# A change to a kernel

A Trainium2 kernel in Tile. Each change is traced through the code before it is run; then its result is given, and at the end why.

## The inputs

The reference program's inputs, by name, type and shape:

~~~text
x: float32 [2708, 256]
adj: int32 [2708, 2708]
L0_gnn_W: float32 [256, 256]
L0_gnn_a: float32 [512]
L0_ffn_Wg: float32 [256, 8]
L0_ffn_bg: float32 [8]
L0_ffn_W1: float32 [8, 256, 1024]
L0_ffn_b1: float32 [8, 1024]
L0_ffn_W2: float32 [8, 1024, 256]
L0_ffn_b2: float32 [8, 256]
L1_gnn_W_gcn: float32 [255, 255]
L1_gnn_W_att: float32 [256, 256]
L1_gnn_a_att: float32 [512, 1]
L1_ffn_gate_w: float32 [256, 16]
L1_ffn_gate_b: float32 [16]
L1_ffn_w1: float32 [16, 256, 512]
L1_ffn_b1: float32 [16, 512]
L1_ffn_w2: float32 [16, 512, 256]
L1_ffn_b2: float32 [16, 256]
L1_ffn_gamma: float32 [256]
L1_ffn_beta: float32 [256]
~~~

## The kernel

This version passes the check below. Parts that the changes do not touch are left out, as marked.

~~~python
import math
from contextlib import ExitStack
import concourse.bass as bass
import concourse.tile as tile
from concourse import mybir
from concourse.masks import make_identity
from concourse._compat import with_exitstack
F32 = mybir.dt.float32
F32R = mybir.dt.float32r
F8 = mybir.dt.float8e4
BF16 = mybir.dt.bfloat16
ET = mybir.EngineType
LANDED = mybir.DependencyInfo(mybir.DependencyClass.Sync, mybir.DependencyReason.DATA)
I32 = mybir.dt.int32
AF = mybir.ActivationFunctionType
OP = mybir.AluOpType
AX = mybir.AxisListType
PSUM = bass.MemoryType.PSUM
DRAM = bass.MemoryType.DRAM
P = 128
LN_EPS = 1e-5
TINY = 2.0 ** -100
MIN_NORM = 1e-15
THETA_EPS = 2.0 ** -23
LEAST = math.acosh(1.0 + THETA_EPS)
LN_TABLE = "natural_log_exp_and_others"
TANH_TABLE = "exp_and_others"
class Turns:
    def __init__(self):
        self.now, self.due = 0, []
    def start(self, piece, after=0):
        self.due.append([self.now + after, piece])
    def step(self):
        for entry in list(self.due):
            if entry[0] <= self.now:
                wait = next(entry[1], None)
                if wait is None:
                    self.due.remove(entry)
                else:
                    entry[0] = self.now + wait
        self.now += 1
    def finish(self):
        while self.due:
            self.now = max(self.now, min(entry[0] for entry in self.due))
            self.step()
# ... lines 46 to 71 left out
):
    nc = tc.nc
    ctx.enter_context(tc.manual_schedule(engines={ET.PE, ET.Activation, ET.DVE, ET.SP}))
    N, D = x.shape
    DC = D // P
    T = -(-N // P)
    TF = N // P
    TAIL = N - TF * P
    assert D == 256 and 0 < TAIL < P and T == TF + 1
    tiles = [(t, P if t < TF else TAIL) for t in range(T)]
# ... lines 82 to 84 left out
    sixes = [tiles[k:k + 6] for k in range(0, T, 6)]
    W = T * P
    RW = D + 3
    const = ctx.enter_context(tc.tile_pool(name="const", bufs=1))
    row = ctx.enter_context(tc.tile_pool(name="row", bufs=2))
    sm = ctx.enter_context(tc.tile_pool(name="scalars", bufs=1))
    dram = ctx.enter_context(tc.tile_pool(name="dram", bufs=1, space=DRAM))
    stage = {}
    def psum_stage(**tags):
        if "scope" in stage:
            stage["scope"].close()
        stage["scope"] = ExitStack()
        stage["n"] = stage.get("n", 0) + 1
        stage["pool"] = stage["scope"].enter_context(
            tc.tile_pool(name=f"psum{stage['n']}", bufs=1, space=PSUM))
        stage["tags"] = tags
    ctx.callback(lambda: stage["scope"].close())
    def ps_tile(name, tag="wide", dtype=F32):
        return stage["pool"].tile([P, 2048 // mybir.dt.size(dtype)], dtype, name=name, tag=tag,
                                  bufs=stage["tags"][tag])
    def row_tile(name, bufs):
        return row.tile([P, D], F32, name=name, tag=name, bufs=bufs)
    psum_stage(wide=2, mt=2, acc=4)
    def broadcast_rows(name, src, offset, n, queue=nc.gpsimd, pool=const):
        tl = pool.tile([P, n], F32, name=name)
        queue.dma_start(
            tl, bass.AP(tensor=src.tensor, offset=src.offset + offset, ap=[[0, P], [1, n]])
        )
        return tl
    def rows_in_chunks(name, src, pool=const, queue=nc.gpsimd):
        tl = pool.tile([P, DC, src.shape[1]], F32, name=name)
        queue.dma_start(tl, src.rearrange("(c p) f -> p c f", p=P))
        return tl
    mask_scope = ctx.enter_context(ExitStack())
    mask_t = mask_scope.enter_context(tc.tile_pool(name="mask", bufs=1)).tile(
        [P, T, W], F8, name="mask_t")
    room_scope = ExitStack()
    rooms = [room_scope.enter_context(tc.tile_pool(name=f"room{k}", bufs=1)).tile(
        [P, 4096], F32, name=f"room{k}") for k in range(2)]
    a0_scope = ExitStack()
    a0_pool = a0_scope.enter_context(tc.tile_pool(name="a0", bufs=1))
    def adj_rows(i):
        return rooms[i % 2][:, :N].bitcast(I32)
    def mask_rows(i):
        return rooms[i % 2][:, N:N + N // 2].bitcast(BF16)
    def load_adj(i, r):
        nc.sync.dma_start(adj_rows(i)[:r], adj[i * P:i * P + r, :])
    x_all = a0_pool.tile([P, T, D], F32, name="x_all")
    LAG = 4
    def load_x(t0, t1):
        nc.sync.dma_start(
            x_all[:, t0:t1, :], x[t0 * P:t1 * P, :].rearrange("(t p) d -> p t d", p=P)
        )
    def z_tile(name):
        return a0_pool.tile([P, 2 * P], F32, name=name, tag="z", bufs=LAG + 3)
# ... lines 140 to 153 left out
    ident = const.tile([P, P], F32, name="ident")
    make_identity(nc, ident)
    def filled(name, value, cols=1, dtype=F32, pool=const):
        tl = pool.tile([P, cols], dtype, name=name)
        nc.gpsimd.memset(tl, value)
        return tl
    def counted(name, pattern, base, step, cols, dtype=F32):
        tl = const.tile([P, cols], dtype, name=name)
        nc.gpsimd.iota(tl, pattern=pattern, base=base, channel_multiplier=step,
                       allow_small_or_imprecise_dtypes=True)
        return tl
    eps, x_total = filled("eps", LN_EPS), filled("x_total", 0.0, D, pool=a0_pool)
    nc.scalar.preload_act_table_set(LN_TABLE)
    w0_t = a0_pool.tile([P, DC, D + 3], F32, name="w0_t")
    for c in range(DC):
        ps = ps_tile("w0_ps")
# ... lines 170 to 174 left out
    def score_weights():
        raw = a0_pool.tile([P, DC, 2], F32, name="raw")
        for c in range(DC):
            for k in range(2):
                junk = row_tile("junk", 4)
                nc.vector.scalar_tensor_tensor(
                    junk, w0_t[:, c, :D], 1.0, a0[k], op0=OP.mult, op1=OP.mult,
                    accum_out=raw[:, c, k:k + 1])
        for k, (which, coef) in enumerate(((1, 0.2), (1, 0.8), (0, 0.8))):
            nc.scalar.activation(w0_t[:, :, D + k], raw[:, :, which], AF.Copy, scale=coef)
    count = [0]
    def stat(n, dtype=F32):
        count[0] += 1
        small = n <= 24
        return sm.tile([P, 24 if small else 48], dtype, name=f"stat{count[0]}",
                       tag="stat" if small else "stat_w", bufs=44 if small else 8)[:, :n]
    def kept(name, fill=None, cols=T):
        tl = sm.tile([P, cols], F32, name=name)
        if fill is not None:
            nc.gpsimd.memset(tl, fill)
        return tl
    def ts(a, s1, op0, s2=None, op1=None, dtype=F32):
        o = stat(a.shape[1], dtype)
        if op1 is None:
            nc.vector.tensor_scalar(o, a, s1, None, op0=op0)
        else:
            nc.vector.tensor_scalar(o, a, s1, s2, op0=op0, op1=op1)
        return o
    def tt(a, b, op, o=None):
        o = stat(a.shape[1]) if o is None else o
        nc.vector.tensor_tensor(o, a, b, op)
        return o
    def sts(a, s, op0, b, op1, o=None):
        o = stat(a.shape[1]) if o is None else o
        nc.vector.scalar_tensor_tensor(o, a, s, b, op0=op0, op1=op1)
        return o
    def recip(a):
        o = stat(a.shape[1])
        nc.vector.reciprocal(o, a)
        return o
    def newton(v, y, plus=0.0, o=None):
        h = sts(sts(v, plus, OP.add, y, OP.mult), -0.5, OP.mult, y, OP.mult)
        return sts(h, 1.5, OP.add, y, OP.mult, o)
    def rsqrt(v, o=None):
        shifted = ts(v.bitcast(I32), 1, OP.logical_shift_right, dtype=I32)
        y = ts(shifted, -1.0, OP.mult, float(0x5F3759DF), OP.add, dtype=I32).bitcast(F32)
        for _ in range(2):
            y = newton(v, y)
        return newton(v, y, o=o)
# ... lines 224 to 237 left out
    class Norm:
        def __init__(self, name):
            self.mv = kept(f"mv_{name}", 1.0, cols=2 * T).rearrange("p (t k) -> p t k", k=2)
            self.rstd = kept(f"rstd_{name}")
        def stats(self, src, t, r):
            st = row.tile([P, 6], F32, name="bn")
            nc.vector.bn_stats(st[:r], src)
            nc.vector.bn_aggr(self.mv[:r, t, :], st[:r])
        def root(self, group):
            lo, n = group[0][0], len(group)
            o = self.rstd[:, lo:lo + n]
            nc.scalar.activation(o, self.mv[:, lo:lo + n, 1], AF.Ln, bias=eps)
            nc.scalar.activation(o, o, AF.Exp, scale=-0.5)
        def mend(self, group):
            lo, n = group[0][0], len(group)
            o = self.rstd[:, lo:lo + n]
            newton(self.mv[:, lo:lo + n, 1], o, LN_EPS, o)
        def apply(self, dst, src, t, r):
            nc.vector.tensor_scalar(dst, src, self.mv[:r, t, 0:1], self.rstd[:r, t:t + 1],
                                    op0=OP.subtract, op1=OP.mult)
        def shift(self, group):
            lo, n = group[0][0], len(group)
            return sts(self.mv[:, lo:lo + n, 0], -1.0, OP.mult, self.rstd[:, lo:lo + n], OP.mult)
        def apply_s(self, dst, src, t, r, shift):
            nc.scalar.activation(dst, src, AF.Identity, scale=self.rstd[:r, t:t + 1], bias=shift[:r])
    ln_a0 = Norm("a0")
    def turn_rows(src, r, ps=None):
        if ps is None:
            ps = ps_tile("tr_ps")[:, :D].rearrange("p (c n) -> p c n", n=P)
        for c in range(DC):
            nc.tensor.transpose(ps[:, c, :r], src[:, c * P:(c + 1) * P], ident[:r, :r])
        return ps[:, :, :r]
    def project(ps, lhsT, w, r):
        for c in range(DC):
            nc.tensor.matmul(ps, lhsT[:, c, :r], w[:, c, :], start=(c == 0), stop=(c == DC - 1))
# ... lines 273 to 275 left out
    ident_bf = const.tile([P, P], BF16, name="ident_bf")
# ... lines 277 to 284 left out
    w1x = const.tile([P, DC, 2 * D], F32, name="w1x")
# ... lines 286 to 294 left out
    of_32 = const.tile([P, 1], F32, name="of_32")
# ... lines 296 to 298 left out
    def blocks_of(E):
        return (2 * N - E) // P + E
    def sums_d(name, zero=False):
        t = dram.tile([N + P, D], F32, name=name)
        if zero:
            nc.sync.dma_start(t[:TF * P, :].rearrange("(t p) d -> p t d", p=P),
                              nobody[:, :D].unsqueeze(1).to_broadcast([P, TF, D]))
            nc.sync.dma_start(t[TF * P:N, :], nobody[:TAIL, :D])
        nc.sync.dma_start(t[N:, :], nobody[:, :D])
        return t
    class Router:
        def __init__(self, layer, E, groups, w_gate, b_gate):
            self.w_gate, self.b_gate, self.E, self.layer = w_gate, b_gate, E, layer
            self.blocks = NB = blocks_of(E)
            self.rows_d = dram.tile([NB * P, RW], F32, name=f"rows_d{layer}")
            self.logits = sm.tile([P, T, E], F32, name=f"logits{layer}")
            nc.gpsimd.memset(self.logits, 0.0)
            self.hot = sm.tile([P, T, 2, E], BF16, name=f"hot{layer}")
            self.place = sm.tile([P, T, 2], I32, name=f"place{layer}")
            self.tail = sm.tile([P, T, 3], F32, name=f"tail{layer}")
# ... lines 319 to 322 left out
            self.ends = sm.tile([P, len(groups), E], F32, name=f"ends{layer}")
            nc.gpsimd.memset(self.ends, 2.0 ** 22)
            self.groups, self.xt, self.ps, self.rows, self.moves = groups, {}, {}, {}, []
        def fill(self, lo=0, hi=None):
            hi = self.blocks if hi is None else min(hi, self.blocks)
            nc.sync.dma_start(self.rows_d[lo * P:hi * P, :].rearrange("(b p) d -> p b d", p=P),
                              nobody.unsqueeze(1).to_broadcast([P, hi - lo, RW]))
        def turn(self, two):
            ps = ps_tile("tr_ps").rearrange("p (t c n) -> p t c n", c=DC, n=P)
            for q, (t, r) in enumerate(two):
                turn_rows(self.rows[t][:r, :D], r, ps[:, q])
            self.xt[two[0][0]] = ps
        def evict(self, two):
            ps = self.xt.pop(two[0][0])
            xt = row.tile([P, 2, DC, P], F32, name="xts", bufs=2)
            if two[1][1] == P:
                nc.scalar.copy(xt, ps)
            else:
                for q, (t, r) in enumerate(two):
                    nc.scalar.copy(xt[:, q, :, :r], ps[:, q, :, :r])
            for q, (t, r) in enumerate(two):
                self.xt[t] = xt[:, q]
        def gate(self, two):
            ps = ps_tile("gate_ps")[:, :2 * self.E].rearrange("p (t e) -> p t e", e=self.E)
            for q, (t, r) in enumerate(two):
                project(ps[:r, q], self.xt.pop(t), self.w_gate, r)
            self.ps[two[0][0]] = ps
        def take(self, two):
            ps = self.ps.pop(two[0][0])
            for q, (t, r) in enumerate(two):
                nc.vector.tensor_tensor(self.logits[:r, t, :], ps[:r, q], self.b_gate[:r], OP.add)
        def scratch(self, n):
            return row_tile("junk", 4)[:, :n * self.E]
        def pick(self, group, k):
            E, lo, n = self.E, group[0][0], len(group)
            hi = lo + n
            def tiled(v):
                return v.rearrange("p (t e) -> p t e", e=E)
            order = rank[E].unsqueeze(1).to_broadcast([P, n, E])
            seen = self.logits[:, lo:hi]
            if k == 0:
                self.top, first = stat(n), self.tail[:, lo:hi, 1]
                top = self.top
            else:
                rest = tiled(self.scratch(n))
                nc.vector.scalar_tensor_tensor(rest, self.hot[:, lo:hi, 0], -3e38, seen,
                                               op0=OP.mult, op1=OP.add)
                seen, top, first = rest, stat(n), stat(n)
            nc.vector.tensor_reduce(top, seen, AX.X, OP.max)
            at = tiled(self.scratch(n))
            nc.vector.tensor_tensor(at, seen, top.unsqueeze(2).to_broadcast([P, n, E]), OP.is_equal)
            nc.vector.tensor_tensor(at, at, order, OP.mult)
            nc.vector.tensor_reduce(first, at, AX.X, OP.max)
            if group[-1][1] < P:
                nc.vector.tensor_tensor(first, first, valid[:, lo:hi], OP.mult)
            nc.vector.tensor_tensor(self.hot[:, lo:hi, k], order,
                                    first.unsqueeze(2).to_broadcast([P, n, E]), OP.is_equal)
            if k == 1:
                nc.vector.tensor_tensor(self.tail[:, lo:hi, 2], self.top, top, OP.subtract)
                for t, r in group:
                    nc.gpsimd.tensor_copy(self.rows[t][:r, D:], self.tail[:r, t])
        def rank(self, group):
            E, lo, n = self.E, group[0][0], len(group)
            hot = self.hot[:, lo:lo + n]
            bank = ps_tile("rank_ps")
            ps = bank[:, :2 * n * E].rearrange("p (t k e) -> p t k e", k=2, e=E)
            sums = bank[:, 256:256 + E]
            nc.tensor.matmul(ps, tri, hot, start=True, stop=False)
            nc.tensor.matmul(ps[:, :, 1], ones_bf, hot[:, :, 0], start=False, stop=n == 1)
            for q in range(n - 1):
                m = 2 * (n - 1 - q)
                for k in range(2):
                    nc.tensor.matmul(ps[:, q + 1:].rearrange("p t k e -> p (t k) e"), ones_bf,
                                     hot[:, q, k].unsqueeze(1).to_broadcast([P, m, E]),
                                     start=False, stop=q == n - 2 and k == 1)
            for q in range(n):
                for k in range(2):
                    nc.tensor.matmul(sums, ones_bf, hot[:, q, k], start=q + k == 0,
                                     stop=q == n - 1 and k == 1)
            self.ps[lo] = ps, sums
        def number(self, group):
            E, lo, n, g = self.E, group[0][0], len(group), self.groups.index(group)
            ps, sums = self.ps.pop(lo)
            hot = self.hot[:, lo:lo + n].rearrange("p t k e -> p (t k) e")
            ps = ps.rearrange("p t k e -> p (t k) e")
            v = nc.vector
            def small(name, dtype=F32):
                return row.tile([P, E], dtype, name=name, tag=f"{name}{E}", bufs=2)
            def wide(a):
                return a.unsqueeze(1).to_broadcast([P, 2 * n, E])
            over, pages, ends = small("over"), small("pages", I32), self.ends[:, g]
            v.tensor_tensor(over, sums, self.room, OP.subtract)
            v.tensor_scalar(pages, over, 0.0, P - 1.0, op0=OP.max, op1=OP.add)
            v.tensor_scalar(pages, pages, 7, 7, op0=OP.logical_shift_right,
                            op1=OP.logical_shift_left)
            v.tensor_tensor_scan(ends, pages, pages, self.ends[:, g - 1, E - 1:] if g else 0.0,
                                 op0=OP.add, op1=OP.bypass)
            jump = small("jump")
            v.tensor_tensor(jump, ends, pages, OP.subtract)
            v.tensor_tensor(jump, jump, self.page, OP.subtract)
            at = self.scratch(2 * n).rearrange("p (t e) -> p t e", e=E)
            past = self.scratch(2 * n).rearrange("p (t e) -> p t e", e=E)
            v.tensor_tensor(past, ps, wide(self.room), OP.is_ge)
            v.tensor_tensor(at, ps, wide(self.next), OP.add)
            v.tensor_tensor(past, past, wide(jump), OP.mult)
            v.tensor_tensor(at, at, past, OP.add)
            v.tensor_tensor(at, at, hot, OP.mult)
            with nc.allow_low_precision(reason="whole numbers below 2 ** 24"):
                v.tensor_reduce(self.place[:, lo:lo + n].rearrange("p t k -> p (t k)"), at, AX.X,
                                OP.add)
            v.copy_predicated(self.page, pages, ends)
            v.tensor_tensor(self.room, pages, over, OP.subtract)
            v.tensor_tensor(self.next, self.page, self.room, OP.subtract)
            for t, r in group:
                for k in range(2):
                    ins = nc.gpsimd.indirect_dma_start(
                        out=self.rows_d[:, :], in_=self.rows[t][:r], in_offset=None,
                        out_offset=bass.IndirectOffsetOnAxis(ap=self.place[:r, t, k:k + 1],
                                                             axis=0))
                    for other in self.moves:
                        tc.declare_no_dep(ins.ins, other, reason="every row has its place")
                    self.moves.append(ins.ins)
                del self.rows[t]
        def whose(self, name):
            NB, E, G = self.blocks, self.E, len(self.groups)
            whole, each = stat(1), stat(1)
            junk = row.tile([P, G * E], F32, name="ended", tag=f"ended{E}", bufs=1)
# ... lines 450 to 460 left out
    def parts_of(name, b2):
        E = b2.shape[0]
        whole = [a0_pool.tile([P, D], F32, name="xn", bufs=4) for _ in range(2)]
        part = [a0_pool.tile([P, D], F32, name="xt", bufs=3)[:, :P].bitcast(BF16) for _ in range(3)]
# ... lines 465 to 472 left out
        res = const.tile([P, D], BF16, name=name)
# ... lines 474 to 477 left out
    class Experts:
        def __init__(self, layer, router, w1, b1, w2, func, sums, rooms):
            self.layer, self.router, self.w1, self.w2 = layer, router, w1, w2
            self.func, self.sums, self.b1 = func, sums, b1
            _, _, self.F = w1.shape
            self.FC, self.NB = self.F // P, router.blocks
            self.rooms, self.rows = [], {}
            for room in rooms:
                self.add_room(room)
        def add_room(self, room):
            n = DC * self.F
            self.rooms.append((room[:, :n].rearrange("p (c f) -> p c f", f=self.F),
                               room[:, n:].rearrange("p (c d) -> p c d", d=D)))
        def table(self, ps, name, pool):
            tl = pool.tile([1, self.NB], I32, name=f"{name}{self.layer}")
            nc.scalar.copy(tl, ps[:1])
            return tl
        def choose(self, b, table):
            self.e = nc.values_load(table[0:1, b:b + 1], engines=[ET.SP], min_val=0,
                                    max_val=self.router.E - 1)
        def load_w1(self, b):
            nc.sync.dma_start(self.rooms[b % len(self.rooms)][0], self.w1[bass.ds(self.e, 1)].rearrange(
                "o (c p) f -> p (o c) f", p=P))
        def load_w2(self, b):
            nc.sync.dma_start(self.rooms[b % len(self.rooms)][1], self.w2[bass.ds(self.e, 1)].rearrange(
                "o (c p) d -> p (o c) d", p=P))
        def load_first(self, pool):
            table = self.table(self.router.whose("early_ps"), "early", pool)
            for b in range(2):
                self.choose(b, table)
                self.load_w1(b)
                self.load_w2(b)
        def fetch(self, b):
            xg = self.pool.tile([P, RW], F32, name="xg", bufs=8)
            ins = nc.sync.dma_start(xg, self.router.rows_d[b * P:(b + 1) * P, :])
            for other in self.router.moves:
                tc.add_manual_dep(ins.ins, other.name, LANDED, reason="any group's row")
            self.rows[b] = xg
        def tables(self):
            NB, plan = self.NB, self.pool
            ps = self.router.whose("whose_ps")
            self.whose = self.table(ps, "whose", plan)
            hot = plan.tile([P, NB], F32, name=f"hot_e{self.layer}")
            nc.vector.tensor_scalar(hot, ps, of_32, None, op0=OP.is_equal)
            self.hot = plan.tile([P, NB], BF16, name=f"hot_b{self.layer}")
            nc.gpsimd.tensor_copy(self.hot, hot)
            self.mine = plan.tile([P, NB], F32, name=f"mine{self.layer}")
            nc.vector.tensor_scalar(self.mine, ps, -1.0, float(self.router.E), op0=OP.mult,
                                    op1=OP.add)
            self.bias = plan.tile([P, self.FC, NB], F32, name=f"bias{self.layer}")
            for f in range(self.FC):
                ps = ps_tile("bias_ps")
                nc.tensor.matmul(ps[:, :NB], self.b1_rows[:, f * P:(f + 1) * P], hot[:self.router.E],
                                 start=True, stop=True)
                nc.scalar.copy(self.bias[:, f, :], ps[:, :NB])
        def turn(self, b):
            xt = self.pool.tile([P, DC, P], F32, name="xg_t", bufs=2)
            nc.scalar.copy(xt, turn_rows(self.rows[b][:, :D], P))
            return xt
        def weigh(self, b):
            xg = self.rows[b]
            side, w = (self.pool.tile([P, 1], F32, name=nm, bufs=3) for nm in ("side", "w"))
            nc.vector.tensor_scalar(side, xg[:, D + 1:D + 2], self.mine[:, b:b + 1], -0.5,
                                    op0=OP.is_equal, op1=OP.add)
            nc.scalar.activation(w, xg[:, D + 2:D + 3], AF.Tanh, scale=side)
            return w
        def hidden(self, b, xt):
            ht = self.pool.tile([P, self.FC, P], F32, name="ht", bufs=2)
            w1_b = self.rooms[b % len(self.rooms)][0]
            for f in range(self.FC):
                ps = ps_tile("hid_ps")
                for c in range(DC):
                    nc.tensor.matmul(ps[:, :P], w1_b[:, c, f * P:(f + 1) * P], xt[:, c, :],
                                     start=(c == 0), stop=(c == DC - 1))
                nc.scalar.activation(ht[:, f, :], ps[:, :P], self.func,
                                     bias=self.bias[:, f, b:b + 1])
            return ht
        def outputs(self, b, ht, w):
            ps = ps_tile("out_ps", "acc")
            nc.tensor.matmul(ps[:, :D], self.hot[:96, b:b + 1].to_broadcast([96, P]),
                             b2_parts[self.layer][:96],
                             start=True, stop=False)
            for f in range(self.FC):
                nc.tensor.matmul(ps[:, :D], ht[:, f, :], self.rooms[b % len(self.rooms)][1][:, f, :],
                                 start=False, stop=(f == self.FC - 1))
            nc.vector.tensor_scalar(w, w, 0.5, 0.5, op0=OP.mult, op1=OP.add)
            yo = self.pool.tile([P, D], F32, name="yo", bufs=4)
            nc.vector.tensor_scalar(yo, ps[:, :D], w, None, op0=OP.mult)
            nc.gpsimd.indirect_dma_start(
                out=self.sums[b % len(self.sums)][:, :], in_=yo, in_offset=None,
                out_offset=bass.IndirectOffsetOnAxis(ap=self.rows.pop(b)[:, D:D + 1].bitcast(I32),
                                                     axis=0), compute_op=OP.add)
        def run(self, pool, aside=lambda: None, beside=lambda b: None):
            self.pool = pool
            self.add_room(pool.tile([P, 2 * DC * self.F], F32, name="room2"))
            self.b1_rows = pool.tile(list(self.b1.shape), F32, name=f"b1_{self.layer}")
            nc.sync.dma_start(self.b1_rows, self.b1)
            for b in range(5):
                self.fetch(b)
            self.tables()
            aside()
            xts, late = {0: self.turn(0)}, None
            for b in range(self.NB):
                if b + 2 < self.NB:
                    self.choose(b + 2, self.whose)
                    self.load_w1(b + 2)
                ht = self.hidden(b, xts.pop(b))
                if b + 1 < self.NB:
                    xts[b + 1] = self.turn(b + 1)
                if late is not None:
                    self.outputs(*late)
                if b + 2 < self.NB:
                    self.load_w2(b + 2)
                if b + 5 < self.NB:
                    self.fetch(b + 5)
                late = (b, ht, self.weigh(b))
                beside(b)
            self.outputs(*late)
    router0 = Router(0, E0, pairs, wg0, bg0)
    ln_f0 = Norm("f0")
    g_all = a0_pool.tile([P, T, D + 3], F32, name="g_all0")
    e_bc = a0_pool.tile([P, W], F32, name="e_bc")
    nc.gpsimd.memset(g_all[:, TF, D:], 0.0)
    nc.gpsimd.memset(g_all[:, TF, D:D + 1], TINY)
    KT = TAIL + 1
    xts, accs, zs, mts = {}, {}, {}, {}
    def front(t, r):
        xn = a0_pool.tile([P, D], F32, name="xn", bufs=4)
# ... lines 606 to 608 left out
        ps = turn_rows(xn[:r], r)
        yield 1
        xt = a0_pool.tile([P, D], F32, name="xt", bufs=3).rearrange("p (c n) -> p c n", n=P)
        nc.scalar.copy(xt[:, :, :r], ps)
        yield 1
        ps = ps_tile("h_ps", "acc")
        project(ps[:r, :D + 3], xt, w0_t, r)
        yield 1 if t < TF else 2
        nc.scalar.activation(g_all[:r, t, D:], ps[:r, D:D + 3], AF.Exp)
        nc.scalar.activation(g_all[:r, t, :D], ps[:r, :D], AF.Copy, scale=g_all[:r, t, D:D + 1])
# ... lines 619 to 621 left out
    def front_mean():
        ps = ps_tile("total_ps", "acc")[:, :DC * 32].rearrange("p (c n) -> p c n", n=32)
        for c in range(DC):
            nc.tensor.matmul(ps[:, c], x_total[:, c * P:(c + 1) * P], ones_f, start=True, stop=True)
        total = a0_pool.tile([P, DC, 32], F32, name="total")
        yield 1
        nc.scalar.copy(total, ps)
        yield 1
        mean = ps_tile("mean_ps", "acc")
        project(mean[:32, :D], total, w0_t[:, :, :D], 32)
        yield 1
        nc.scalar.activation(g_all[:32, TF, :D], mean[:32, :D], AF.Copy, scale=TINY / N)
    def front_spread(pair):
        ps = ps_tile("e_ps", "acc")
        for k, (t, r) in enumerate(pair):
            nc.tensor.transpose(ps[:, k * P:k * P + r],
                                g_all[:r, t, D + 2:D + 3].to_broadcast([r, P]), ident[:r, :r])
        yield 1
        lo = pair[0][0] * P
        n = (len(pair) - 1) * P + pair[-1][1]
        nc.vector.tensor_copy(e_bc[:, lo:lo + n], ps[:, :n])
    def mask_turn(i, r, part):
        ps = ps_tile("mt_ps", "mt", BF16).rearrange("p (c n) -> p c n", n=P)
        for k, (c, w) in enumerate(tiles[8 * part:8 * part + 8]):
            nc.tensor.transpose(ps[:w, k, :r], mask_rows(i)[:r, c * P:c * P + w], ident_bf[:r, :r])
        mts[i, part] = ps
    def mask_keep(i, r, part):
        ps, cs = mts.pop((i, part)), tiles[8 * part:8 * part + 8]
        full = sum(w == P for _, w in cs)
        lo = cs[0][0]
        nc.scalar.copy(mask_t[:, lo:lo + full, i * P:i * P + r], ps[:, :full, :r],
                       saturate=False)
        if full < len(cs):
            nc.scalar.copy(mask_t[:TAIL, TF, i * P:i * P + r], ps[:TAIL, full, :r], saturate=False)
    def mask_tile(i, r, first, turn, keep):
        nc.vector.tensor_scalar(mask_rows(i)[:r], adj_rows(i)[:r], 0.0, None, op0=OP.is_gt)
        if i + 2 < T:
            load_adj(*tiles[i + 2])
        yield first
        for part in range(3):
            mask_turn(i, r, part)
            yield keep
            mask_keep(i, r, part)
            yield turn - keep
    def weigh(pair, j):
        k = P if j < TF else KT
        lo, n = pair[0][0] * P, (len(pair) - 1) * P + pair[-1][1]
        zr = a0_pool.tile([P, 2 * P], F32, name="zr", bufs=3)
        nc.scalar.activation(zr[:k, :n], e_bc[:k, lo:lo + n], AF.Relu, bias=minus_one[:k],
                             scale=g_all[:k, j, D + 1:D + 2])
        z = z_tile("z")
        nc.vector.scalar_tensor_tensor(z[:k, :n], zr[:k, :n], 1.0, mask_t[:k, j, lo:lo + n],
                                       op0=OP.add, op1=OP.mult)
        zs[pair[0][0], j] = z
    def gather(pair, j):
        k = P if j < TF else KT
        z = zs.pop((pair[0][0], j))
        for q, (i, r) in enumerate(pair):
            if j == 0:
                accs[i] = ps_tile("att_ps", "acc")
            nc.tensor.matmul(accs[i][:r, :D + 1], z[:k, q * P:q * P + r], g_all[:k, j, :D + 1],
                             start=(j == 0), stop=(j == TF))
    def close0(pair, ahead, behind):
        for i, r in pair:
            ps = accs.pop(i)
            ri = row.tile([P, 1], F32, name="rinv")
# ... lines 688 to 697 left out
        for t, r in pair:
            router0.rows[t] = a0_pool.tile([P, RW], F32, name="xr", bufs=6)
# ... lines 700 to 718 left out
    experts0 = Experts(0, router0, L0_ffn_W1, L0_ffn_b1, L0_ffn_W2, AF.Gelu, sums0, rooms)
    def mask_first(k):
        yield from mask_tile(*tiles[k], 1, 2, 1)
# ... lines 722 to 726 left out
    def read_tile():
        group = next(g for g in firsts if g[0][0] <= read <= g[-1][0])
        ln_a0.stats(x_all[:group[read - group[0][0]][1], read, :], *group[read - group[0][0]])
        if read == group[-1][0]:
            turns.start(deviations(group))
    def deviations(group):
        ln_a0.root(group)
        yield 1
        ln_a0.mend(group)
    START = T - 1
    for step in range(START + T * len(pairs)):
        for _ in range(fills.get(step, 0)):
# ... lines 739 to 746 left out
        if step < T:
            turns.start(front(*tiles[step]))
        if step == T:
            turns.start(front_mean())
        if step == START:
            sums0 += [sums_d(f"sums0_{k}", zero=k == 1) for k in range(2)]
        if step >= START:
            k, j = divmod(step - START, T)
            weigh(pairs[k], j)
            late.append((pairs[k], j))
            if len(late) > LAG:
                gather(*late.pop(0))
            if j == LAG - 1 and k > 0:
                turns.start(close0(pairs[k - 1], LAG, 3), 3)
            if k + 1 < len(pairs) and j in (0, 11):
                nxt = pairs[k + 1]
                if j // 11 < len(nxt):
                    turns.start(mask_tile(*nxt[j // 11], 4, 4, 3))
            if j == 8 and k in (1, 2):
                b2_parts.append(parts_of(f"b2_{k - 1}", (L0_ffn_b2, L1_ffn_b2)[k - 1]))
            if k == len(pairs) - 1 and j == 14:
                experts0.load_first(sm)
        turns.step()
    for last in late:
        gather(*last)
    turns.start(close0(pairs[-1], 0, 0))
    turns.finish()
    a0_scope.close()
    psum_stage(wide=5, acc=3)
    def load_combined(pool):
        w_gcn = pool.tile([P, DC, D], F32, name="w_gcn")
        w_gcn_t = pool.tile([P, DC, D], F32, name="w_gcn_t")
        att_x = pool.tile([P, DC, D + 1], F32, name="att_x")
        nc.gpsimd.memset(w_gcn, 0.0)
        nc.sync.dma_start(w_gcn[1:P, 0, 1:], L1_gnn_W_gcn[0:P - 1, :])
        nc.sync.dma_start(w_gcn[:, 1, 1:], L1_gnn_W_gcn[P - 1:D - 1, :])
        nc.sync.dma_start(att_x[:, :, :D], L1_gnn_W_att.rearrange("(c p) f -> p c f", p=P))
        a1_j = broadcast_rows("a1_j", L1_gnn_a_att, D, D, nc.sync, pool)
        return w_gcn, w_gcn_t, att_x, a1_j
    def combine_weights(w_gcn, w_gcn_t, att_x, a1_j):
        for c in range(DC):
            junk = row_tile("junk", 4)
            nc.vector.scalar_tensor_tensor(junk, att_x[:, c, :D], 1.0, a1_j, op0=OP.mult,
                                           op1=OP.mult, accum_out=att_x[:, c, D:])
            nc.gpsimd.tensor_copy(w1x[:, c, :D - 1], w_gcn[:, c, 1:])
            ps = ps_tile("w1_ps")
            for o in range(DC):
                nc.tensor.transpose(ps[:, o * P:(o + 1) * P], w_gcn[:, o, c * P:(c + 1) * P],
                                    ident)
            nc.scalar.copy(w_gcn_t[:, c, :], ps[:, :D])
        for c in range(DC):
            ps = ps_tile("w1_ps")
            for m in range(DC):
                nc.tensor.matmul(ps[:, :D + 1], w_gcn_t[:, m, c * P:(c + 1) * P],
                                 att_x[:, m, :], start=(m == 0), stop=(m == DC - 1))
            nc.scalar.copy(w1x[:, c, D - 1:], ps[:, :D + 1])
    with tc.tile_pool(name="experts0", bufs=1) as pool:
        l1_weights = load_combined(pool)
        experts0.run(pool, lambda: combine_weights(*l1_weights))
    room_scope.close()
    stage.pop("scope").close()
    acc_scope = ExitStack()
    acc_pool = acc_scope.enter_context(tc.tile_pool(name="psum_acc", bufs=1, space=PSUM))
    def acc_tile():
        return acc_pool.tile([P, 512], F32, name="att_ps", tag="acc", bufs=3)
    psum_stage(tr=2, u=3)
    side = mask_scope.enter_context(tc.tile_pool(name="side", bufs=1))
    h_all = side.tile([P, T, D + 1], F32, name="h_all1")
    nc.gpsimd.memset(h_all[:, TF, :], 0.0)
    att_scope = ExitStack()
    att = att_scope.enter_context(tc.tile_pool(name="att1", bufs=1))
    halves = [att.tile([P, T, D + 2], F32R, name=f"half{k}") for k in range(2)]
# ... lines 819 to 821 left out
    HALF = T // 2
    wide_masks = {}
    def widen(i, part):
        m = att.tile([P, HALF, P], F32R, name="wide_mask", bufs=4)
        src = mask_t[:, part * HALF:(part + 1) * HALF, i * P:(i + 1) * P]
        if part:
            nc.gpsimd.tensor_copy(m, src)
        else:
            nc.scalar.copy(m, src)
        wide_masks[i, part] = m
    ln_a1 = Norm("a1")
    c0, scale, p_all, p_scale = kept("c0", 1.0), kept("scale"), kept("p_all"), kept("p_scale")
    norms = kept("norms", 1.0, 2 * T).rearrange("p (k t) -> p k t", k=2)
    def fetch_rows(tl, src, group):
        full = [t for t, r in group if r == P]
        if full:
            lo = full[0] * P
            nc.sync.dma_start(tl[:, :len(full)], src[lo:lo + len(full) * P, :].rearrange(
                "(t p) d -> p t d", p=P))
        if len(full) < len(group):
            nc.sync.dma_start(tl[:TAIL, len(full)], src[TF * P:N, :])
    x_d = dram.tile([N, D], F32, name="x_d")
    def keep_rows(src, pair):
        if pair[1][1] == P:
            lo = pair[0][0] * P
            nc.sync.dma_start(x_d[lo:lo + 2 * P, :].rearrange("(t p) d -> p t d", p=P), src)
        else:
            for q, (t, r) in enumerate(pair):
                nc.sync.dma_start(x_d[t * P:t * P + r, :], src[:r, q])
    def project1(pair):
        xa = h_all[:, pair[0][0]:pair[0][0] + 2, :D]
        xb = side.tile([P, 2, D], F32, name="xp", bufs=4)
# ... lines 854 to 856 left out
        if pair[1][1] == P:
            nc.gpsimd.tensor_tensor(xa, xa, xb, OP.add)
        else:
            for q, (t, r) in enumerate(pair):
                nc.gpsimd.tensor_tensor(xa[:r, q], xa[:r, q], xb[:r, q], OP.add)
        yield 1
        keep_rows(xa, pair)
        for q, (t, r) in enumerate(pair):
            ln_a1.stats(xa[:r, q], t, r)
        yield 1
# ... lines 867 to 869 left out
        xp = [side.tile([P, RW], F32, name="xr", bufs=14)[:, :D] for _ in pair]
# ... lines 871 to 873 left out
        ps = ps_tile("tr_ps", "tr").rearrange("p (t c n) -> p t c n", c=DC, n=P)
# ... lines 875 to 878 left out
        xt = row.tile([P, 2, DC, P], F32, name="xts", bufs=2)
# ... lines 880 to 897 left out
    def minus(v):
        nc.vector.tensor_scalar(v[..., 1:], v[..., :1].bitcast(F32), -1.0, None, op0=OP.mult)
    def factors1(lo, n):
# ... lines 901 to 914 left out
        part = sts(wx, LEAST, OP.max, recip(ts(wx, MIN_NORM, OP.max)), OP.mult)
# ... lines 916 to 925 left out
        if hi == T:
# ... lines 927 to 932 left out
            for half in last:
                minus(half[:32])
    def split(t, r, src, by):
        nc.scalar.activation(halves[0][:r, t, :D], src, AF.Copy, scale=by)
        nc.vector.scalar_tensor_tensor(halves[1][:r, t, :D], src, by,
                                       halves[0][:r, t, :D].bitcast(F32),
                                       op0=OP.mult, op1=OP.subtract)
    def split_h(lo, hi):
        for t, r in tiles[lo:hi]:
            split(t, r, h_all[:r, t, :D], p_scale[:r, t:t + 1])
    def sum_up(i, j):
        k = P if j < TF else KT
        if i not in accs:
            accs[i] = acc_tile()
        for half_k in halves:
            nc.tensor.matmul(accs[i][:, :D + 2], wide_masks[i, j // HALF][:k, j % HALF, :],
                             half_k[:k, j, :], start=(j == 0 and half_k is halves[0]),
                             stop=(j == TF and half_k is halves[1]))
    def add_h(mean, lo, hi):
        for t, r in tiles[lo:hi]:
            nc.tensor.matmul(mean[:32, :D], scale[:r, t:t + 1].to_broadcast([r, 32]),
                             h_all[:r, t, :D], start=t == 0, stop=t == TF)
# ... lines 955 to 957 left out
    FIRST = 12
    for k in range(len(pairs) + 11):
        if k < len(pairs):
            turns.start(project1(pairs[k]))
        turns.step()
# ... lines 963 to 971 left out
    turns.finish()
    psum_stage(wide=5)
    mean = ps_tile("mean_ps")
    for j in range(FIRST):
        for i in range(2):
# ... lines 977 to 989 left out
    emb_sq, sig_sq = kept("emb_sq", 1.0), kept("sig_sq", 32.0)
    router1 = Router(1, E1, sixes, wg1, bg1)
    router1.fill()
    sums1 = [sums_d(f"sums1_{k}", zero=k == 1) for k in range(2)]
    x1 = emb
    ln_f1, ln_y = Norm("f1"), Norm("y")
    def finish1(t, r):
        ps = accs.pop(t)
        inv = row.tile([P, 2], F32, name="inv")
        nc.vector.reciprocal(inv[:r], ps[:r, D:D + 2])
        ri, ni = inv[:, :1], inv[:, 1:]
        lo, ex = (side.tile([P, D], F32, name=nm, bufs=2) for nm in ("lo", "ex"))
# ... lines 1002 to 1010 left out
        nc.scalar.activation(ex[:r, 1:], emb[:r, t, 1:], AF.Square, accum_out=emb_sq[:r, t:t + 1])
        group = next((g for g in sixes if g[-1][0] == t), None)
        if group is not None:
            turns.start(points1(group), 1)
    def log_of(w):
        bits = ts(w.bitcast(I32), 2.0 ** -23 * math.log(2.0), OP.mult,
                  -(127 - 0.043) * math.log(2.0), OP.add)
        for _ in range(2):
            e = stat(w.shape[1])
            nc.scalar.activation(e, bits, AF.Exp)
            yield 2
            part = tt(tt(w, e, OP.subtract), recip(tt(w, e, OP.add)), OP.mult)
            bits = sts(part, 2.0, OP.mult, bits, OP.add)
            yield 1
        return bits
    def points1(group):
        lo, n = group[0][0], len(group)
        hi = lo + n
        xq = []
        for k in range(0, n, 2):
            xp = side.tile([P, 2, D], F32, name="xp", bufs=4)
            fetch_rows(xp, x_d, group[k:k + 2])
            xq += [xp[:, 0], xp[:, 1]]
        sq = emb_sq[:, lo:hi]
        v = stat(2 * n)
# ... lines 1036 to 1043 left out
        inward = ts(inward, 0.5, OP.mult)
        yield 1
        for q, (t, r) in enumerate(group):
            nc.scalar.activation(emb[:r, t, 1:], emb[:r, t, 1:], AF.Tanh, scale=inward[:r, q:q + 1])
            nc.scalar.activation(row_tile("junk", 4)[:r, 1:], emb[:r, t, 1:], AF.Square, scale=0.5,
                                 bias=half[:r], accum_out=sig_sq[:r, t:t + 1])
            yield 1
        yield 1
        y = rsqrt(sig_sq[:, lo:hi])
        s_n, e = tt(sig_sq[:, lo:hi], y, OP.mult), stat(n)
        nc.scalar.activation(e, s_n, AF.Exp)
        yield 1
        ie = recip(e)
        out_half = sts(tt(e, ie, OP.subtract), 0.25, OP.mult, y, OP.mult)
        cosh = ts(tt(e, ie, OP.add), 0.5, OP.mult)
        for q, (t, r) in enumerate(group):
            by = out_half[:r, q:q + 1]
            nc.gpsimd.tensor_scalar(xq[q][:r, 1:], xq[q][:r, 1:], by, None, op0=OP.add)
            nc.gpsimd.tensor_scalar(x1[:r, t, 0:1], xq[q][:r, 0:1], cosh[:r, q:q + 1], None,
                                    op0=OP.add)
        yield 2
        for q, (t, r) in enumerate(group):
            nc.vector.scalar_tensor_tensor(x1[:r, t, 1:], emb[:r, t, 1:], out_half[:r, q:q + 1],
                                           xq[q][:r, 1:], op0=OP.mult, op1=OP.add)
            ln_f1.stats(x1[:r, t, :], t, r)
            yield 1
        dev = ln_f1.rstd[:, lo:hi]
        rsqrt(ts(ln_f1.mv[:, lo:hi, 1], LN_EPS, OP.add), dev)
        shift = ln_f1.shift(group)
        yield 1
        for q, (t, r) in enumerate(group):
            router1.rows[t] = side.tile([P, RW], F32, name="xr", bufs=14)
            ln_f1.apply_s(router1.rows[t][:r, :D], x1[:r, t, :], t, r, shift[:, q:q + 1])
            nc.sync.dma_start(sums1[0][t * P:t * P + r, :], router1.rows[t][:r, :D])
            if q % 2:
                turns.start(logits1(group[q - 1:q + 1]), 4)
                yield 1
        yield 11
        router1.pick(group, 0)
        yield 1
        router1.pick(group, 1)
        yield 8
        router1.rank(group)
        yield 3
        router1.number(group)
    def logits1(two):
        router1.turn(two)
        yield 2
        router1.evict(two)
        yield 2
        router1.gate(two)
        yield 2
        router1.take(two)
    for i in range(2, T):
        for part in range(4):
            for j in range(T * part // 4, T * (part + 1) // 4):
                sum_up(i, j)
            if i == 2 and part == 0:
                for old in range(2):
                    turns.start(finish1(*tiles[old]), old)
            if part == 0 and i + 1 < T:
                widen(i + 1, 0)
                widen(i + 1, 1)
            turns.step()
        turns.start(finish1(*tiles[i]))
    att_scope.close()
    rooms1 = [ctx.enter_context(tc.tile_pool(name=f"room1_{k}", bufs=1)).tile(
        [P, 2048], F32, name=f"room1_{k}") for k in range(2)]
    experts1 = Experts(1, router1, L1_ffn_w1, L1_ffn_b1, L1_ffn_w2, AF.Relu, sums1, rooms1)
    experts1.load_first(sm)
    turns.finish()
    stage.pop("scope").close()
    acc_scope.close()
    psum_stage(wide=5, acc=3)
    gamma_beta = ctx.enter_context(tc.tile_pool(name="gamma_beta", bufs=1))
    gamma = broadcast_rows("gamma", L1_ffn_gamma, 0, D, pool=gamma_beta)
    beta = broadcast_rows("beta", L1_ffn_beta, 0, D, pool=gamma_beta)
    def add_beta(b):
        if 4 <= b < 4 + T:
            t, r = tiles[b - 4]
            nc.gpsimd.tensor_tensor(x1[:r, t, :], x1[:r, t, :], beta[:r], OP.add)
    with tc.tile_pool(name="experts1", bufs=1) as pool:
        experts1.run(pool, beside=add_beta)
    psum_stage(wide=8)
    y_all = mask_t.rearrange("p t w -> p (t w)").bitcast(F32)[:, :2 * T * D].rearrange(
        "p (k t d) -> p k t d", k=2, d=D)
    for chunk in chunks:
        lo = chunk[0][0]
        for k in range(2):
            fetch_rows(y_all[:, k, lo:lo + len(chunk)], sums1[k], chunk)
    def last1(chunk):
        ys = [ps_tile("y_ps")[:, :D] for _ in chunk]
        for q, (t, r) in enumerate(chunk):
            for k in range(2):
                nc.tensor.matmul(ys[q][:r], ident[:r, :r], y_all[:r, k, t], start=k == 0, stop=k == 1)
        yield 1
        for q, (t, r) in enumerate(chunk):
            ln_y.stats(ys[q][:r], t, r)
        ln_y.root(chunk)
        yield 1
        ln_y.mend(chunk)
        shift = ln_y.shift(chunk)
        for q, (t, r) in enumerate(chunk):
            y = y_all[:r, 0, t]
            ln_y.apply_s(y, ys[q][:r], t, r, shift[:, q:q + 1])
            nc.gpsimd.tensor_tensor(y, y, gamma[:r], OP.mult)
        yield 1
        for q, (t, r) in enumerate(chunk):
            nc.vector.tensor_tensor(x1[:r, t, :], x1[:r, t, :], y_all[:r, 0, t], OP.add)
            nc.sync.dma_start(out[t * P:t * P + r, :], x1[:r, t, :])
    nc.scalar.preload_act_table_set(LN_TABLE)
    turns = Turns()
    for chunk in chunks:
        turns.start(last1(chunk))
        turns.step()
    turns.finish()
_INS = [
    "x", "adj", "L0_gnn_W", "L0_gnn_a", "L0_ffn_Wg", "L0_ffn_bg", "L0_ffn_W1", "L0_ffn_b1",
    "L0_ffn_W2", "L0_ffn_b2", "L1_gnn_W_gcn", "L1_gnn_W_att", "L1_gnn_a_att", "L1_ffn_gate_w",
    "L1_ffn_gate_b", "L1_ffn_w1", "L1_ffn_b1", "L1_ffn_w2", "L1_ffn_b2", "L1_ffn_gamma",
    "L1_ffn_beta",
]
def kernel(**inputs):
# ... lines 1167 to 1173 left out
    for name in _INS:
        a = _np.ascontiguousarray(_np.asarray(inputs[name]))
        arrays[f"in_{name}_dram"] = a
        args.append(nc.dram_tensor(f"in_{name}_dram", a.shape, _mybir.dt.from_np(a.dtype),
                                   kind="ExternalInput").ap())
    args.append(nc.dram_tensor("out_0_dram", inputs["x"].shape, _mybir.dt.float32,
# ... lines 1180 to 1185 left out
~~~

## The check

Each version is built for the chip and then run in the instruction-level simulator with its race detector on. The run must end, and the outputs must be finite and agree with the reference within bounds. A version can fail by a data race, a semaphore race, a deadlock, NaN or inf, wrong values, a read of memory that it has not written, or a refusal by the build. The simulator fills memory that was never written with NaN and refuses most reads of bytes that still belong to an earlier tile. Tile gives a tile its slot at its first write; tiles of one tag take their slots in the order in which the code first writes them, while other ready work may be reordered; a deadlock over slots is found when the kernel is built.

## Change 1, to the kernel above

~~~diff
--- before.py
+++ after.py
@@ -570,10 +570,10 @@
         def run(self, pool, aside=lambda: None, beside=lambda b: None):
             self.pool = pool
             self.add_room(pool.tile([P, 2 * DC * self.F], F32, name="room2"))
+            for b in range(5):
+                self.fetch(b)
             self.b1_rows = pool.tile(list(self.b1.shape), F32, name=f"b1_{self.layer}")
             nc.sync.dma_start(self.b1_rows, self.b1)
-            for b in range(5):
-                self.fetch(b)
             self.tables()
             aside()
             xts, late = {0: self.turn(0)}, None
@@ -801,8 +801,7 @@
                                  att_x[:, m, :], start=(m == 0), stop=(m == DC - 1))
             nc.scalar.copy(w1x[:, c, D - 1:], ps[:, :D + 1])
     with tc.tile_pool(name="experts0", bufs=1) as pool:
-        l1_weights = load_combined(pool)
-        experts0.run(pool, lambda: combine_weights(*l1_weights))
+        experts0.run(pool, lambda: combine_weights(*load_combined(pool)))
     room_scope.close()
     stage.pop("scope").close()
     acc_scope = ExitStack()
@@ -1018,7 +1017,7 @@
         for _ in range(2):
             e = stat(w.shape[1])
             nc.scalar.activation(e, bits, AF.Exp)
-            yield 2
+            yield 1
             part = tt(tt(w, e, OP.subtract), recip(tt(w, e, OP.add)), OP.mult)
             bits = sts(part, 2.0, OP.mult, bits, OP.add)
             yield 1
@@ -1047,8 +1046,8 @@
             nc.scalar.activation(emb[:r, t, 1:], emb[:r, t, 1:], AF.Tanh, scale=inward[:r, q:q + 1])
             nc.scalar.activation(row_tile("junk", 4)[:r, 1:], emb[:r, t, 1:], AF.Square, scale=0.5,
                                  bias=half[:r], accum_out=sig_sq[:r, t:t + 1])
-            yield 1
-        yield 1
+            if q % 2:
+                yield 1
         y = rsqrt(sig_sq[:, lo:hi])
         s_n, e = tt(sig_sq[:, lo:hi], y, OP.mult), stat(n)
         nc.scalar.activation(e, s_n, AF.Exp)
@@ -1058,15 +1057,21 @@
         cosh = ts(tt(e, ie, OP.add), 0.5, OP.mult)
         for q, (t, r) in enumerate(group):
             by = out_half[:r, q:q + 1]
-            nc.gpsimd.tensor_scalar(xq[q][:r, 1:], xq[q][:r, 1:], by, None, op0=OP.add)
-            nc.gpsimd.tensor_scalar(x1[:r, t, 0:1], xq[q][:r, 0:1], cosh[:r, q:q + 1], None,
-                                    op0=OP.add)
+            if group is sixes[-1]:
+                nc.scalar.activation(xq[q][:r, 1:], xq[q][:r, 1:], AF.Identity, bias=by)
+                nc.scalar.activation(x1[:r, t, 0:1], xq[q][:r, 0:1], AF.Identity,
+                                     bias=cosh[:r, q:q + 1])
+            else:
+                nc.gpsimd.tensor_scalar(xq[q][:r, 1:], xq[q][:r, 1:], by, None, op0=OP.add)
+                nc.gpsimd.tensor_scalar(x1[:r, t, 0:1], xq[q][:r, 0:1], cosh[:r, q:q + 1], None,
+                                        op0=OP.add)
         yield 2
         for q, (t, r) in enumerate(group):
             nc.vector.scalar_tensor_tensor(x1[:r, t, 1:], emb[:r, t, 1:], out_half[:r, q:q + 1],
                                            xq[q][:r, 1:], op0=OP.mult, op1=OP.add)
             ln_f1.stats(x1[:r, t, :], t, r)
-            yield 1
+            if q % 2:
+                yield 1
         dev = ln_f1.rstd[:, lo:hi]
         rsqrt(ts(ln_f1.mv[:, lo:hi, 1], LN_EPS, OP.add), dev)
         shift = ln_f1.shift(group)
@@ -1077,14 +1082,13 @@
             nc.sync.dma_start(sums1[0][t * P:t * P + r, :], router1.rows[t][:r, :D])
             if q % 2:
                 turns.start(logits1(group[q - 1:q + 1]), 4)
-                yield 1
         yield 11
         router1.pick(group, 0)
         yield 1
         router1.pick(group, 1)
-        yield 8
+        yield 6
         router1.rank(group)
-        yield 3
+        yield 2
         router1.number(group)
     def logits1(two):
         router1.turn(two)
@@ -1095,8 +1099,8 @@
         yield 2
         router1.take(two)
     for i in range(2, T):
-        for part in range(4):
-            for j in range(T * part // 4, T * (part + 1) // 4):
+        for part in range(6):
+            for j in range(T * part // 6, T * (part + 1) // 6):
                 sum_up(i, j)
             if i == 2 and part == 0:
                 for old in range(2):
@@ -1116,15 +1120,17 @@
     acc_scope.close()
     psum_stage(wide=5, acc=3)
     gamma_beta = ctx.enter_context(tc.tile_pool(name="gamma_beta", bufs=1))
-    gamma = broadcast_rows("gamma", L1_ffn_gamma, 0, D, pool=gamma_beta)
-    beta = broadcast_rows("beta", L1_ffn_beta, 0, D, pool=gamma_beta)
+    last = {}
     def add_beta(b):
-        if 4 <= b < 4 + T:
-            t, r = tiles[b - 4]
-            nc.gpsimd.tensor_tensor(x1[:r, t, :], x1[:r, t, :], beta[:r], OP.add)
+        if b == 2:
+            for name, src in (("gamma", L1_ffn_gamma), ("beta", L1_ffn_beta)):
+                last[name] = broadcast_rows(name, src, 0, D, nc.sync, gamma_beta)
+        if 6 <= b < 6 + T:
+            t, r = tiles[b - 6]
+            nc.gpsimd.tensor_tensor(x1[:r, t, :], x1[:r, t, :], last["beta"][:r], OP.add)
     with tc.tile_pool(name="experts1", bufs=1) as pool:
         experts1.run(pool, beside=add_beta)
-    psum_stage(wide=8)
+    psum_stage(wide=5, acc=3)
     y_all = mask_t.rearrange("p t w -> p (t w)").bitcast(F32)[:, :2 * T * D].rearrange(
         "p (k t d) -> p k t d", k=2, d=D)
     for chunk in chunks:
@@ -1146,11 +1152,18 @@
         for q, (t, r) in enumerate(chunk):
             y = y_all[:r, 0, t]
             ln_y.apply_s(y, ys[q][:r], t, r, shift[:, q:q + 1])
-            nc.gpsimd.tensor_tensor(y, y, gamma[:r], OP.mult)
-        yield 1
-        for q, (t, r) in enumerate(chunk):
-            nc.vector.tensor_tensor(x1[:r, t, :], x1[:r, t, :], y_all[:r, 0, t], OP.add)
-            nc.sync.dma_start(out[t * P:t * P + r, :], x1[:r, t, :])
+            nc.gpsimd.tensor_tensor(y, y, last["gamma"][:r], OP.mult)
+        yield 1
+        for two in (chunk[:2], chunk[2:]):
+            lo = two[0][0] if two else 0
+            ps = ps_tile("out_ps", "acc")
+            for q, (t, r) in enumerate(two):
+                for k, part in enumerate((x1[:r, t, :], y_all[:r, 0, t])):
+                    nc.tensor.matmul(ps[:r, q * D:(q + 1) * D], ident[:r, :r], part,
+                                     start=k == 0, stop=k == 1)
+            for q, (t, r) in enumerate(two):
+                nc.scalar.copy(y_all[:r, 1, t], ps[:r, q * D:(q + 1) * D])
+                nc.sync.dma_start(out[t * P:t * P + r, :], y_all[:r, 1, t])
     nc.scalar.preload_act_table_set(LN_TABLE)
     turns = Turns()
     for chunk in chunks:
~~~

### Trace

**1. Hunks, in order.**
- `Experts.run`: the five `fetch` calls move ahead of the `b1_rows` load (SP queue).
- `experts0.run`: `load_combined(pool)` now runs inside `aside`, after `tables()`.
- `log_of`: `yield 2` becomes `yield 1`.
- `points1`, Tanh/Square and statistics loops: one yield per two tiles; a lone `yield 1` is removed.
- `points1`, last group: two gpsimd adds become ACT `Identity` with a bias.
- `points1`, rows loop: the yield after each `turns.start(logits1(...), 4)` is removed; `yield 8` becomes 6 and `yield 3` becomes 2.
- Layer 1 loop: six parts instead of four.
- gamma/beta: loaded on SP at `b == 2` into dict `last`; the beta add moves to blocks 6 and up.
- Last stage: PSUM `wide=8` becomes `wide=5, acc=3`.
- `last1`: the final add becomes PE matmuls into `out_ps` (tag `acc`), an ACT copy to `y_all[:r, 1, t]`, then the DMA.

**2. Fetches before `b1_rows`.** Does `tables()` still read `b1_rows` after it is written? `nc.sync.dma_start(self.b1_rows, self.b1)` still precedes `self.tables()`. Five `xg` tiles fit `bufs=8`. The `bias_ps` matmul merely starts later.

**3. `load_combined` in `aside`.** Python evaluates `load_combined(pool)` before `combine_weights` is entered, so `w_gcn`, `att_x` and `a1_j` have writers before readers. The `w_gcn` memset and its DMAs overlap in one tile, which Tile tracks. The pool is still open. Nothing is lost here.

**4. Three evictions in one step, with `xts` at `bufs=2`.** All three `logits1` of a six-tile group now start in one step s: turn at s+4, evict at s+6, gate at s+8, take at s+10. The third `nc.scalar.copy(xt, ps)` therefore needs the slot of pair 0, freed by `gate` of pair 0 on PE two steps later. Can PE reach that gate while ACT stands still? The PE work between is `sum_up`, whose masks come from `widen(i + 1, 0)` on ACT and `widen(i + 1, 1)` on GpSimd, issued at part 0 of tile i. That is six steps before `sum_up(i + 1, 0)`, so any mask from ACT used within two steps was issued there before the eviction. The gate needs `xts` of pair 0 (already copied) and one `wide` bank: three `tr_ps` plus `gate_ps` make four of five, and the third gate reuses a bank freed by eviction 0. ACT stalls, but the printed lines show no cycle.

**5. `pick` after `take`.** Take falls at s+10; `yield 11` puts `pick(group, 0)` at s+11. `self.logits` is complete in program order. `rank` stores `self.ps[lo]` after `take` has popped that key. Closed.

**6. Yields and the six parts.** Are tiles covered? The mask tag `saturate` code handles up to three parts of eight, and rooms of 4096 columns hold N + N/2, so T is at most 22. With T = 22 the bounds are 0, 3, 7, 11, 14, 18, 22: every j once. Group starts are now farther apart in steps (36, not 24, between six-tile groups), which loosens `xp`, `xr` and `stat` reuse. Pairs are even, so `if q % 2` yields on each pair. Data order is Tile's.

**7. ACT `Identity` adds.** `xq + by` with a `[r,1]` fp32 bias: the Trainium skill's page on ScalarE gives `func(scale * in + bias)` with per-partition pointer operands, in SBUF. `group is sixes[-1]` compares the same object that `finish1` takes from `sixes`. Legal and equal in value.

**8. gamma and beta.** Arguments `(name, src, 0, D, nc.sync, gamma_beta)` match `broadcast_rows`. At b = 2 both are written; the first beta read is at b = 6, the last at b = 5 + T. `blocks_of` gives (2N−E)//P + E, here 58 blocks, so every tile is reached. The earlier `for last in late` has finished before `last = {}`. The gamma read follows `run`. Fine.

**9. `out_ps` arithmetic.** Two tiles of 256 fp32 fill one 2 KiB bank. Their groups run one after the other, so the second `start` clears only bits of a finished sum, per the Trainium skill's PSUM page. `y_all[:r, 1, t]` was read by the first matmuls and is free to overwrite. An empty `chunk[2:]` leaves an unwritten tile, harmless.

**10. `wide=5` against `last1`'s lifetimes.** How many `y_ps` live at once? For chunk c: y matmuls at step c, stats and root at c+1, mend and `apply_s` (the last reader of `ys`) at c+2, output at c+3. The definition of `chunks` is left out; `chunk[:2], chunk[2:]` with the guard `if two else 0` indicates four tiles, with a short last chunk. Three tiles would serve the argument as well.

- Step 0: y(0) takes banks 1 to 4.
- Step 1: stats(0). y(1) takes bank 5; its next tiles wait on PE for apply(0).
- Step 2: apply(0) needs only mend(0), which precedes stats(1) on DVE. It runs and frees banks 1 to 4; y(1) finishes with three of them, stats(1) follows. y(2) then takes the one free bank; its second tile needs a bank of y(1), freed by apply(1) at step 3.
- Step 3: `Turns.step` walks entries oldest first, so chunk 0 goes first: its `nc.tensor.matmul(ps[:r, q * D...` is issued on PE behind the stalled y(2), and `nc.scalar.copy(y_all[:r, 1, t], ...)` on ACT waits for that matmul. Only then comes chunk 1's `ln_y.apply_s` on ACT.

**11. Is the circle closed?** y(2) on PE waits for apply(1). Apply(1) sits on ACT behind the copy of chunk 0. That copy waits for chunk 0's output matmul. That matmul sits on PE behind y(2). `tc.manual_schedule(engines={ET.PE, ET.Activation, ET.DVE, ET.SP})` keeps both engines in code order, so neither can step aside. Before, `wide=8` held two chunks of four, and the last segment used DVE and SP only, so neither half of the circle existed. The three `acc` banks do not help, since `y_ps` uses tag `wide`.

**12. Weighing.** Step 4 has a stall without a visible cycle. Step 11 has a cycle on every schedule that respects code order, met at the third chunk; it rests on chunks of three or more tiles, which the new slicing strongly implies. The forecast is that the build's slot allocation finds a deadlock over the `wide` tag of the last stage.

Verdict before the run: it deadlocks (chance of passing: 7 in 100).

### Result

The version deadlocked.

~~~text
DeadlockException: Deadlock detected!
Tile y_ps_14321 (needed by I-14326, InstMatmult from kernel.py::1144) is waiting for a slot of tag 'wide' of pool 'psum6' (bufs=5); all of that tag's slots are held by y_ps_14279, y_ps_14280, y_ps_14281, y_ps_14282, y_ps_14320.
If the tiles on a line above must be live at the same time, raise bufs= for their tag or give some of them another tag.
  line 1194, in kernel: with _tile.TileContext(nc) as tc:
~~~

## Trying a fix

Steps 10 and 11 found this: y_ps_14321 is the third chunk's second tile, I-14326 its first matmul; y_ps_14279 to y_ps_14282 belong to the second chunk, y_ps_14320 to the third. A repair must put `apply_s` of the second chunk ahead of the first chunk's `nc.scalar.copy` on ACT.

~~~diff
--- before.py
+++ after.py
@@ -1155,11 +1155,14 @@
             nc.gpsimd.tensor_tensor(y, y, last["gamma"][:r], OP.mult)
         yield 1
-        for two in (chunk[:2], chunk[2:]):
-            lo = two[0][0] if two else 0
+        outs = []
+        for two in filter(None, (chunk[:2], chunk[2:])):
             ps = ps_tile("out_ps", "acc")
+            outs.append((two, ps))
             for q, (t, r) in enumerate(two):
                 for k, part in enumerate((x1[:r, t, :], y_all[:r, 0, t])):
                     nc.tensor.matmul(ps[:r, q * D:(q + 1) * D], ident[:r, :r], part,
                                      start=k == 0, stop=k == 1)
+        yield 1
+        for two, ps in outs:
             for q, (t, r) in enumerate(two):
                 nc.scalar.copy(y_all[:r, 1, t], ps[:r, q * D:(q + 1) * D])
~~~

The copies of chunk c now come one turn after its output matmuls, so ACT meets `apply_s` of chunk c + 1 first and the stalled y matmuls get their banks. Each chunk holds two `out_ps` tiles across the yield; the next chunk's matmuls follow those copies in code order, so `acc=3` suffices. The empty slice no longer makes a tile. The remaining risk is a race or wrong value elsewhere in the change that the deadlock hid. Chance of passing: 88 in 100.

The patched version passed the check.

The run confirms that the moved copies let the build finish and the outputs agree; the patched version was not run on a chip. It cures the fault. It gives up only the placement of the copy and store in the turn of their matmuls. "Each chunk holds two `out_ps` tiles" is false for a last chunk of one or two tiles. "A repair must put `apply_s` of the second chunk ahead" is too strong. A second `turns.step()` after each `last1` start, which was not run, would instead put the first chunk's output matmuls ahead of the third chunk's y matmuls on PE, and so also break the circle. Skipping the empty slice was not tested alone.

## Why change 1 failed

The rule that decides is that of in-order engines over finite slots: the instruction that frees a bank must not stand, on its own engine, behind work that waits for an instruction queued after the stalled one on the engine that needs the bank. It comes from `tc.manual_schedule`, the code order and the build's message. Before the change, `wide=8` held two whole chunks, and the final add on DVE left no late PE-to-ACT link.

On a chip. The build stops while the instructions are being ordered, so no program exists and nothing reaches a chip.

The trace in hindsight. Steps 10 and 11 decided it, with the right cause. The message also settles that the chunks in question have four tiles, which step 10 inferred because `chunks` is left out.

Two small slips do not touch the outcome. Step 10 says "apply(0) needs only mend(0)"; it also needs `shift = ln_y.shift(chunk)`, its bias, still ahead of stats(1) on DVE. Step 6 speaks of "The mask tag `saturate` code"; `saturate` is a copy argument, and the three parts come from `for part in range(3)`.

The patched version keeps the stall that step 4 examined, so that doubt is settled for the check.

To carry over. When a change to a manually scheduled pipeline cuts a tag's slots or adds a stage that crosses engines, count the slots of the chunks in flight. Then check in each engine's code order that the instruction freeing a slot is not behind work that waits, directly or through other engines, for something queued after the stalled instruction. Waiting for something queued before the stalled instruction on its engine closes no circle by itself: in the patched order the first chunk's copy precedes the third chunk's `apply_s`, but its matmul precedes the fourth chunk's y matmuls.
